# A change to a kernel

A Trainium2 kernel in Tile for eight cores. Each change is traced through the code before it is run; then its result is given, and at the end why.

## The inputs

From the reference program:

~~~python
kernel_name = 'mk_seq_postln_d1_jaxref_r4_c9e7ab'
_drawn_inputs = setup_float32
def setup_float32(seed: int=0):
    np.random.seed(seed)
    _w = jnp.asarray
    def _L0_attn_setup():
        import jax, jax.numpy as jnp
        import numpy as np
        B, T, D_MODEL, D_STATE = (8, 512, 256, 64)
        key = jax.random.key(0)
        ks = jax.random.split(key, 11)
        def lecun(k, shape):
            fan_in = shape[0]
            return jax.random.normal(k, shape, jnp.float32) / jnp.sqrt(jnp.float32(fan_in))
        return {'x': jax.random.normal(ks[0], (B, T, D_MODEL), jnp.float32), 'W_in': lecun(ks[1], (D_MODEL, D_STATE)), 'b_in': jnp.zeros((D_STATE,), jnp.float32), 'W_gate': lecun(ks[2], (D_MODEL, D_MODEL)), 'b_gate': jnp.zeros((D_MODEL,), jnp.float32), 'A': lecun(ks[3], (D_STATE, D_STATE)), 'Bm': lecun(ks[4], (D_STATE, D_STATE)), 'C': lecun(ks[5], (D_MODEL, D_STATE)), 'D': lecun(ks[6], (D_MODEL, D_STATE)), 'W_out': lecun(ks[7], (D_MODEL, D_MODEL)), 'b_out': jnp.zeros((D_MODEL,), jnp.float32)}
    _L0_attn_in = _L0_attn_setup()
    def _L0_ffn_setup():
        import jax, jax.numpy as jnp
        import numpy as np
        def _binarize(w):
            alpha = jax.lax.stop_gradient(jnp.mean(jnp.abs(w), axis=1, keepdims=True))
            bw = alpha * jnp.sign(w)
            return w + jax.lax.stop_gradient(bw - w)
        key = jax.random.key(0)
        k1, k2, k3, k4, k5 = jax.random.split(key, 5)
        D, H = (256, 1024)
        x = jax.random.normal(k1, (64, 196, D), dtype=jnp.float32)
        w1 = jax.random.normal(k2, (H, D), dtype=jnp.float32) * 0.02
        b1 = jax.random.normal(k3, (H,), dtype=jnp.float32) * 0.02
        w2 = jax.random.normal(k4, (D, H), dtype=jnp.float32) * 0.02
        b2 = jax.random.normal(k5, (D,), dtype=jnp.float32) * 0.02
        return {'x': x, 'w1': w1, 'b1': b1, 'w2': w2, 'b2': b2}
    _L0_ffn_in = _L0_ffn_setup()
    _d = {'L0_attn_x': _L0_attn_in['x'], 'L0_attn_W_in': _L0_attn_in['W_in'], 'L0_attn_b_in': _L0_attn_in['b_in'], 'L0_attn_W_gate': _L0_attn_in['W_gate'], 'L0_attn_b_gate': _L0_attn_in['b_gate'], 'L0_attn_A': _L0_attn_in['A'], 'L0_attn_Bm': _L0_attn_in['Bm'], 'L0_attn_C': _L0_attn_in['C'], 'L0_attn_D': _L0_attn_in['D'], 'L0_attn_W_out': _L0_attn_in['W_out'], 'L0_attn_b_out': _L0_attn_in['b_out'], 'L0_ffn_w1': _L0_ffn_in['w1'], 'L0_ffn_b1': _L0_ffn_in['b1'], 'L0_ffn_w2': _L0_ffn_in['w2'], 'L0_ffn_b2': _L0_ffn_in['b2']}
    _x0 = _d['L0_attn_x']
    _d['L0_attn_x'] = jax.random.normal(jax.random.fold_in(jax.random.key(0), 1), (2, 4096, 256), dtype=_x0.dtype)
    del _x0
    return _d
def setup_float32(seed=0):
    import zlib
    import numpy as np
    out = dict(_drawn_inputs(seed))
    spreads = {'L0_attn_b_in': (0.0, 0.52), 'L0_attn_b_gate': (0.0, 0.727), 'L0_attn_b_out': (0.0, 0.1)}
    factors = {'L0_ffn_b1': 8.0, 'L0_ffn_b2': 2.923}
    for name, (base, spread) in spreads.items():
        noise = np.random.default_rng([zlib.crc32(name.encode()), seed]).standard_normal(out[name].shape)
        drawn = base * np.exp(spread * noise) if base else spread * noise
        out[name] = jnp.asarray(drawn.astype(out[name].dtype))
    for name, factor in factors.items():
        out[name] = (out[name] * factor).astype(out[name].dtype)
    return out
def setup_inputs():
    return {k: jnp.asarray(v).astype(jnp.bfloat16) for k, v in setup_float32(0).items()}
~~~

## The kernel

This version passes the check below.

~~~python
import ml_dtypes
import numpy as np
import concourse.bass as bass
import concourse.tile as tile
from concourse import mybir
from concourse.libnrt import PhysicalAddress, logical_to_physical_core_id
from concourse.masks import make_identity
from concourse.replica_groups import get_dma_mask_from_physical
BF = mybir.dt.bfloat16
F16 = mybir.dt.float16
F32 = mybir.dt.float32
AF = mybir.ActivationFunctionType
OP = mybir.AluOpType
AX = mybir.AxisListType
NT = 1024
L = 8
C = 128
HC = 3
WARM = 18
HALF = 64
UC = HALF + HC
EPS = 1e-5
TOL = 2.0 ** -7
BIG = 3e38
NDUMMY = 4
PIECES = ((0, 2), (2, 4), (4, 5), (5, 6), (6, 7), (7, 8))
def input_shard_spec():
    return {}
def kernel(tc, ins, outs):
    nc = tc.nc
    x = ins["L0_attn_x"]
    xf = x[:, :, :].rearrange("b t d -> (b t) d")
    of = outs[0][:, :, :].rearrange("b t d -> (b t) d")
    pid = nc.sync.partition_id()
    live = np.ones(8, np.float32)
    live[[0, 4]] = 0.0
    mtab = nc.inline_tensor(np.repeat(live[:, None], 64, 1))
    hal = HC * L
    ht = np.zeros((8, hal, hal + L * UC), np.float32)
    ht[:, :, 0:hal] = live[:, None, None] * np.eye(hal)
    mr = np.ones((8, 2, L, UC), np.float32)
    mr[:, 0, :, 0:HC] = live[:, None, None]
    ht[:, 0:2, hal:] = mr.reshape(8, 2, L * UC)
    htab = nc.inline_tensor(ht.astype(ml_dtypes.bfloat16))
    ftab = nc.inline_tensor(-np.eye(8, 1, dtype=np.float32))
    with tc.sbuf_pool(name="k", bufs=1) as kp, tc.psum_pool(name="ps", bufs=1) as pp, \
            tc.sbuf_pool(name="wk", bufs=4) as wk, tc.manual_schedule():
        body(tc, nc, ins, xf, of, pid, ftab, mtab, htab, kp, pp, wk)
def body(tc, nc, ins, xf, of, pid, ftab, mtab, htab, kp, pp, wk):
    def rows(nme):
        return ins[nme][:, :].rearrange("(k p) s -> p k s", p=128)
    def sb(shape, name, dt=BF):
        return kp.tile(shape, dt, name=name)
    win = sb([128, 2, 64], "win")
    w1 = sb([128, 8, 256], "w1")
    bm = sb([64, 64], "bm")
    am = sb([64, 64], "am")
    nc.scalar.dma_start(out=win[:], in_=rows("L0_attn_W_in"))
    nc.scalar.dma_start(out=bm[:], in_=ins["L0_attn_Bm"][:, :])
    nc.scalar.dma_start(out=am[:], in_=ins["L0_attn_A"][:, :])
    hm_t = sb([HC * L, HC * L + L * UC], "hm_t")
    pid_a = nc.scalar.partition_id()
    nc.scalar.dma_start(out=hm_t[:], in_=htab[bass.ds(pid_a, 1), :, :].rearrange("o p q -> (o p) q"))
    hd = hm_t[:, 0:HC * L]
    mrow = hm_t[0:2, HC * L:].rearrange("p (j c) -> p j c", j=L)
    ident = sb([128, 128], "ident")
    make_identity(nc, ident[:])
    bsel = sb([128, 2], "bsel")
    nc.gpsimd.memset(bsel[:], 0.0)
    for hf in range(2):
        nc.gpsimd.dma_start(out=bsel[hf * 64:hf * 64 + 64, hf:hf + 1], in_=ins["L0_attn_b_in"][:].unsqueeze(1))
    mask = sb([64, 1], "mask", F32)
    xs = sb([128, L, 256], "xs")
    xh = sb([HC * L, 256], "xh")
    xsrc = xf[bass.ds(pid * NT, NT), :].rearrange("(p j) d -> p j d", p=128)
    hbase = ((pid + 7) % 8) * NT + (NT - HC * L)
    nc.sync.dma_start(out=xs[:, 6:8, :], in_=xsrc[:, 6:8, :])
    nc.sync.dma_start(out=xh[:], in_=xf[bass.ds(hbase, HC * L), :])
    nc.sync.dma_start(out=xs[:, 0:3, :], in_=xsrc[:, 0:3, :])
    nc.sync.dma_start(out=xs[:, 3:6, :], in_=xsrc[:, 3:6, :])
    wg = sb([128, 2, 256], "wg")
    cdr = sb([128, 2, 2, 64], "cdr")
    wo = sb([128, 2, 256], "wo")
    w2 = sb([128, 2, 1024], "w2")
    nc.sync.dma_start(out=mask[:], in_=mtab[bass.ds(pid, 1), :].rearrange("o p -> p o"))
    nc.sync.dma_start(out=w1[:], in_=rows("L0_ffn_w1"))
    nc.sync.dma_start(out=w2[:], in_=rows("L0_ffn_w2"))
    nc.sync.dma_start(out=wo[:], in_=rows("L0_attn_W_out"))
    first = sb([1, 1], "first", F32)
    nc.sync.dma_start(out=first[:], in_=ftab[bass.ds(pid, 1), :])
    brow = sb([10, 128], "brow")
    bb = sb([128, 512], "bb")
    nc.gpsimd.dma_start(out=brow[0:2, :], in_=ins["L0_attn_b_gate"][:].rearrange("(k p) -> k p", p=128))
    nc.gpsimd.dma_start(out=brow[2:10, :], in_=ins["L0_ffn_b1"][:].rearrange("(k p) -> k p", p=128))
    nc.gpsimd.dma_start(out=bb[:, 0:256], in_=ins["L0_attn_b_out"][:].unsqueeze(0).broadcast_to([128, 256]))
    nc.gpsimd.dma_start(out=bb[:, 256:512], in_=ins["L0_ffn_b2"][:].unsqueeze(0).broadcast_to([128, 256]))
    scr = sb([128, 512], "scr")
    nc.vector.memset(scr[:], 0.0)
    tiny = sb([128, 8], "tiny", F32)
    nc.scalar.activation(tiny[:, 0:1], scr[:, 0:1], AF.Gelu)
    nc.scalar.dma_start(out=wg[:], in_=rows("L0_attn_W_gate"))
    nc.scalar.dma_start(out=cdr[:, 0, :, :], in_=rows("L0_attn_C"))
    nc.scalar.dma_start(out=cdr[:, 1, :, :], in_=rows("L0_attn_D"))
    bd = sb([128, 2, 128], "bd")
    nc.vector.memset(bd[:], 0.0)
    wbz = sb([128, 2, 2, 128], "wbz")
    nc.vector.memset(wbz[:], 0.0)
    cdz = sb([128, 2, 2, 256], "cdz")
    winz = sb([128, 2, 2, 128], "winz")
    nc.vector.memset(winz[:], 0.0)
    ident2 = sb([128, 128], "ident2")
    nc.gpsimd.tensor_scalar(ident2[:], ident[:], 2.0, None, OP.mult)
    dd = sb([128, 16], "dd", F32)
    nc.vector.memset(dd[:], 0.0)
    swp = sb([128, 128], "swp", F16)
    nc.gpsimd.tensor_copy(swp[:, 0:64], ident[:, 64:128])
    nc.gpsimd.tensor_copy(swp[:, 64:128], ident[:, 0:64])
    mhalf = sb([128, 2], "mhalf", F32)
    nc.vector.memset(mhalf[:], -0.5)
    nc.gpsimd.memset(cdz[:], 0.0)
    warm = pp.tile([128, 512], F32, name="warm", tag="P3")
    def dummy(n):
        for _ in range(n):
            nc.tensor.matmul(warm[:], scr[:, 0:128], scr[:], start=True, stop=True)
    dummy(NDUMMY)
    winT = sb([64, 2, 128], "winT")
    pw = pp.tile([64, 2, 128], BF, name="pwin", tag="a0")
    for k in range(2):
        nc.tensor.transpose(pw[:, k, :], win[:, k, :], ident[:])
    nc.vector.tensor_copy(winT[:], pw[:])
    dummy(1)
    pwb = pp.tile([128, 2, 64], F32, name="pwb", tag="a1")
    for k in range(2):
        nc.tensor.matmul(pwb[:, k, :], winT[:, k, :], bm[:], start=(k == 0), stop=(k == 1), skip_group_check=True)
    for hf in range(2):
        nc.vector.tensor_copy(bd[hf * 64:hf * 64 + 64, 0, hf * 64:hf * 64 + 64], bm[:])
    dummy(1)
    brb = sb([2, 128], "brb")
    pbb = pp.tile([2, 128], F32, name="pbb", tag="P0")
    nc.tensor.matmul(pbb[:], bsel[:], bd[:, 0, :], start=True, stop=True)
    for hf in range(2):
        nc.vector.tensor_copy(wbz[:, hf, :, hf * 64:hf * 64 + 64], pwb[:])
    nc.vector.tensor_copy(brb[:], pbb[:])
    dummy(1)
    bi32 = sb([128, 1], "bi32", F32)
    for hf in range(2):
        nc.gpsimd.tensor_copy(bd[hf * 64:hf * 64 + 64, 1, hf * 64:hf * 64 + 64], am[:])
    for hf in range(2):
        nc.gpsimd.tensor_copy(winz[:, hf, :, hf * 64:hf * 64 + 64], win[:])
        nc.gpsimd.tensor_copy(bi32[hf * 64:hf * 64 + 64, :], bsel[hf * 64:hf * 64 + 64, hf:hf + 1])
    xT = sb([128, 2, L, C + HC], "xT")
    us = sb([128, L, UC], "us")
    hx = {}
    def xtr_pe(a, b):
        hx[a] = pp.tile([128, 2, b - a, 128], BF, name="ptx", tag={6: "a0", 0: "a1", 3: "P1"}[a])
        for k in range(2):
            for j in range(a, b):
                nc.tensor.transpose(hx[a][:, k, j - a, :], xs[:, j, k * 128:(k + 1) * 128], ident[:])
    def xtr_ev(a, b):
        nc.vector.tensor_copy(xT[:, :, a:b, HC:], hx[a][:])
    def umm(a, b, tag):
        pu = pp.tile([128, b - a, UC], F32, name="pu", tag=tag)
        for k in range(2):
            for hf in range(2):
                nc.tensor.matmul(pu[:], winz[:, hf, k, :], xT[:, k, a:b, hf * HALF:hf * HALF + UC],
                                 start=(k == 0 and hf == 0), stop=(k == 1 and hf == 1))
        nc.vector.tensor_scalar(us[:, a:b, :], pu[:], bi32[:], None, OP.add)
    def umask(a, b):
        nc.vector.tensor_scalar(us[0:64, a:b, 0:HC], us[0:64, a:b, 0:HC], mask[0:64, :], None, OP.mult)
    hw = [sb([128, L, HALF], f"h{q}", F16) for q in range(HC + 1)]
    hm = hw[HC]
    pvs = [None] * (HC + 1)
    START = HC * L - WARM
    def vdir(q, a, b, first):
        if first:
            pvs[q] = pp.tile([128, L, HALF], F32, name="pv", tag=f"v{q % 2}")
        o = pvs[q][:, a:b, :]
        for k in range(2):
            for hf in range(2):
                c0 = hf * HALF + q
                nc.tensor.matmul(o, wbz[:, hf, k, :], xT[:, k, a:b, c0:c0 + HALF], start=(first and k == 0 and hf == 0), stop=False, skip_group_check=True)
        nc.tensor.matmul(o, brb[:], mrow[:, a:b, q:q + HALF], start=False, stop=False, skip_group_check=True)
    def vmm(q, a, b, first):
        if first:
            pvs[q] = pp.tile([128, L, HALF], F32, name="pv", tag=f"v{q % 2}")
        nc.tensor.matmul(pvs[q][:, a:b, :], bd[:, 0, :], us[:, a:b, q:q + HALF], start=first, stop=False, skip_group_check=True)
    def step(s, pre=()):
        q, j = s // L, s % L
        if s > START:
            prev = hw[(s - 1) // L][:, (s - 1) % L, :]
            nc.tensor.matmul(pvs[q][:, j, :], bd[:, 1, :], prev, start=False, stop=(j == L - 1), skip_group_check=True)
        for f in pre:
            f()
        nc.scalar.activation(hw[q][:, j, :], pvs[q][:, j, :], AF.Tanh)
    b32 = sb([128, 10], "b32", F32)
    cd = sb([128, 2, 2, 2, 64], "cd")
    woh = sb([128, 2, 256], "woh")
    tg = sb([128, 2, L, C], "tg")
    qx = sb([128, 2, L, C], "qx")
    x2b = sb([128, L, 256], "x2b")
    sw1T = sb([128, 2, 1024], "sw1T")
    bw2T = sb([128, 8, 256], "bw2T")
    junk = sb([128, 256], "junk")
    s1 = sb([128, 8, 256], "s1")
    s2 = sb([128, 2, 1024], "s2")
    a1 = sb([128, 8], "a1", F32)
    a2 = sb([128, 2, 4], "a2", F32)
    a2s = sb([128, 2], "a2s", F32)
    bbh = sb([128, 256], "bbh")
    Ps = [None] * 4
    def kw(tag):
        d = pp.tile([128, 512], F32, name="kw", tag=tag)
        nc.tensor.matmul(d[:], scr[:, 0:128], scr[:], start=True, stop=True)
    def f_bias():
        pbt = pp.tile([128, 10], BF, name="pbt", tag="a0")
        nc.tensor.transpose(pbt[:], brow[:], ident[0:10, 0:10])
        nc.vector.tensor_scalar(b32[:, 0:2], pbt[:, 0:2], 0.5, None, OP.mult)
        nc.vector.tensor_copy(b32[:, 2:10], pbt[:, 2:10])
    def f_cdup():
        for dup in range(2):
            nc.gpsimd.tensor_copy(cd[:, :, :, dup, :], cdr[:])
    def f_cd():
        pc = pp.tile([128, 2, 256], BF, name="pc", tag="a1")
        for i in range(2):
            for m in range(2):
                nc.tensor.transpose(pc[:, i, m * 128:m * 128 + 128], cd[:, i, m, :, :].rearrange("p a s -> p (a s)"), ident[:])
        for hf in range(2):
            nc.vector.tensor_copy(cdz[hf * 64:hf * 64 + 64, :, hf, :], pc[hf * 64:hf * 64 + 64, :, :])
    gt = {}
    def f_gate(g, m, k, tag):
        gs = slice(g * 4, g * 4 + 4)
        if k == 0:
            gt[g, m] = pp.tile([128, 4, C], F32, name="pg", tag=tag)
        nc.tensor.matmul(gt[g, m][:], wg[:, k, m * 128:m * 128 + 128], xT[:, k, gs, HC:], start=(k == 0), stop=(k == 1))
    def f_gact(g, m, h):
        js = slice(g * 4 + h * 2, g * 4 + h * 2 + 2)
        nc.scalar.activation(tg[:, m, js, :], gt[g, m][:, h * 2:h * 2 + 2, :], AF.Tanh, bias=b32[:, m:m + 1], scale=0.5)
    tm = sb([128, 2, L, C], "tm")
    def f_qx(g, m):
        gs = slice(g * 4, g * 4 + 4)
        nc.vector.tensor_scalar(tm[:, m, gs, :], tg[:, m, gs, :], -1.0, None, OP.add)
        nc.gpsimd.tensor_tensor(qx[:, m, gs, :], tm[:, m, gs, :], xT[:, m, gs, HC:], OP.mult)
    def f_x2b(j):
        nc.gpsimd.tensor_tensor(x2b[:, j, :], xs[:, j, :], bbh[:], OP.add)
    def f_woh():
        nc.vector.tensor_scalar(woh[:], wo[:], 0.5, None, OP.mult)
    def f_P(p):
        Ps[p] = pp.tile([128, 2, 2, 128], F32, name="P", tag=f"P{p}")
        for m in range(2):
            for hf in range(2):
                nc.tensor.matmul(Ps[p][:, m, :, hf * 64:hf * 64 + 64], cdz[:, 1, hf, m * 128:m * 128 + 128],
                                 us[:, 2 * p:2 * p + 2, HC:], start=(m == 0 and hf == 0), stop=False, skip_group_check=True)
    def f_sgn(dst, src):
        nc.vector.tensor_scalar(dst, src, BIG, 1.0, OP.mult, OP.min)
    def f_abs1s(t):
        nc.scalar.activation(junk[:], w1[:, t, :], AF.Abs, scale=1.0 / 256, accum_out=a1[:, t:t + 1])
    def f_abs2(k, t):
        nc.scalar.activation(junk[:], w2[:, k, t * 256:t * 256 + 256], AF.Abs, scale=1.0 / 1024, accum_out=a2[:, k, t:t + 1])
    def f_abs2v(t):
        nc.vector.tensor_reduce(a2[:, 1, t:t + 1], w2[:, 1, t * 256:t * 256 + 256], AX.X, OP.add, apply_absolute_value=True)
    def f_a2(k):
        nc.vector.tensor_reduce(a2s[:, k:k + 1], a2[:, k, :], AX.X, OP.add)
        if k == 1:
            nc.vector.tensor_scalar(a2s[:, 1:2], a2s[:, 1:2], 1.0 / 1024, None, OP.mult)
    def f_scale2(k):
        nc.vector.tensor_scalar(s2[:, k, :], s2[:, k, :], -1.0, a2s[:, k:k + 1], OP.max, OP.mult)
    def f_w1T(k, hh, tag):
        pw = pp.tile([128, 4, 128], BF, name="pw", tag=tag)
        for t in range(4):
            nc.tensor.transpose(pw[:, t, :], s1[:, hh * 4 + t, k * 128:k * 128 + 128], ident[:])
        nc.vector.tensor_scalar(sw1T[:, k, hh * 512:hh * 512 + 512].rearrange("p (t f) -> p t f", t=4), pw[:], -1.0, None, OP.max)
    def f_w2T(k, hh, tag, ev=nc.vector.tensor_copy):
        pw = pp.tile([128, 4, 128], BF, name="pw", tag=tag)
        for t in range(4):
            nc.tensor.transpose(pw[:, t, :], s2[:, k, (hh * 4 + t) * 128:(hh * 4 + t) * 128 + 128], ident[:])
        ev(bw2T[:, hh * 4:hh * 4 + 4, k * 128:k * 128 + 128], pw[:])
    def f_bb():
        nc.vector.tensor_scalar(bbh[:], bb[:, 0:256], 0.5, None, OP.mult)
    fill = {s: [] for s in range(START, (HC + 1) * L)}
    def at(s, f, *a):
        fill[START + s].append(lambda: f(*a))
    at(0, vdir, 1, 6, 8, True)
    at(0, xtr_pe, 3, 6)
    at(0, xtr_ev, 3, 6)
    at(1, vdir, 1, 0, 3, False)
    at(1, f_sgn, s1[:], w1[:])
    at(2, vdir, 1, 3, 6, False)
    at(2, f_bias)
    at(2, f_bb)
    at(2, f_cdup)
    at(3, umm, 3, 6, "P0")
    at(3, umask, 3, 6)
    at(4, umm, 6, 8, "P3")
    at(4, f_gate, 0, 0, 0, "P1")
    at(5, f_gate, 0, 0, 1, "P1")
    at(5, umm, 0, 3, "P0")
    at(5, umask, 0, 3)
    at(5, umask, 6, 8)
    at(6, f_gate, 0, 1, 0, "P2")
    at(6, f_w1T, 0, 0, "a0")
    at(7, f_gate, 0, 1, 1, "P2")
    at(7, vmm, 2, 0, 8, True)
    at(8, f_cd)
    at(8, f_gate, 1, 0, 0, "P1")
    at(9, f_gate, 1, 0, 1, "P1")
    at(9, f_w1T, 1, 0, "a0")
    at(9, f_sgn, s2[:], w2[:])
    at(10, f_gate, 1, 1, 0, "P2")
    at(10, f_P, 0)
    at(10, f_qx, 0, 0)
    at(10, f_qx, 0, 1)
    at(11, f_gate, 1, 1, 1, "P2")
    for j in range(4):
        at(10 + j // 2, f_abs2v, j)
    at(12, f_w1T, 0, 1, "a0")
    at(12, f_a2, 1)
    at(12, f_P, 3)
    at(12, f_qx, 1, 0)
    at(13, f_w1T, 1, 1, "a1")
    at(13, f_scale2, 1)
    at(14, f_P, 1)
    at(14, f_qx, 1, 1)
    at(14, f_woh)
    at(15, vmm, 3, 0, 8, True)
    at(15, f_P, 2)
    at(16, f_w2T, 1, 0, "a0")
    at(17, f_w2T, 1, 1, "a1")
    for t, s in enumerate((3, 4, 5)):
        at(s, f_abs1s, t)
    gl = [(0, 0, 6), (0, 1, 8), (1, 0, 10), (1, 1, 12)]
    for g, m, s in gl:
        at(s, f_gact, g, m, 0)
        at(s + 1, f_gact, g, m, 1)
    for t in range(4):
        at(14 + t, f_abs2, 0, t)
    for j in range(8):
        at((3, 4, 5, 6, 11, 11, 14, 14)[j], f_x2b, j)
    x1 = sb([128, L, 256], "x1")
    x1b = sb([128, L, 256], "x1b")
    x1T = sb([128, 2, L, 128], "x1T")
    evs = [sb([128, 8, (b - a) * 256 + (4 if a == 0 else 0)], f"ev{a}") for a, b in PIECES]
    nc.gpsimd.memset(evs[0][:, :, 2 * 256:], 0.0)
    T = {}
    def stats(srcs):
        n = len(srcs)
        st = wk.tile([128, 2, 6], F32, name="st")
        mv = wk.tile([128, 2, 2], F32, name="mv")
        rs = wk.tile([128, 2], F32, name="rs")
        for i in range(n):
            nc.vector.bn_stats(st[:, i, :], srcs[i])
        for i in range(n):
            nc.vector.bn_aggr(mv[:, i, :], st[:, i, :])
        nc.vector.tensor_scalar(rs[:, 0:n], mv[:, 0:n, 1], EPS, None, OP.add)
        nc.gpsimd.tensor_tensor(rs[:, 0:n], rs[:, 0:n], mhalf[:, 0:n], OP.pow)
        return mv, rs
    def negb(mv, rs, n):
        nb = wk.tile([128, 2], F32, name="nb")
        nc.vector.scalar_tensor_tensor(nb[:, 0:n], mv[:, 0:n, 0], -1.0, rs[:, 0:n], OP.mult, OP.mult)
        return nb
    def norms(dsts, srcs, mv, rs, eng, nb=None):
        n = len(srcs)
        if eng is nc.scalar and nb is None:
            nb = negb(mv, rs, n)
        for i in range(n):
            if eng is nc.vector:
                nc.vector.tensor_scalar(dsts[i], srcs[i], mv[:, i, 0:1], rs[:, i:i + 1], OP.subtract, OP.mult)
            else:
                nc.scalar.activation(dsts[i], srcs[i], AF.Identity, bias=nb[:, i:i + 1], scale=rs[:, i:i + 1])
    def S1(p):
        j = 2 * p
        for m in range(2):
            for hf in range(2):
                nc.tensor.matmul(Ps[p][:, m, :, hf * 64:hf * 64 + 64], cdz[:, 0, hf, m * 128:m * 128 + 128],
                                 hm[:, j:j + 2, :], start=False, stop=(m == 1 and hf == 1), skip_group_check=True)
    def E1(p):
        e = wk.tile([128, 2, 2, 128], BF, name="e")
        nc.vector.scalar_tensor_tensor(e[:], tg[:, :, 2 * p:2 * p + 2, :], 1.0, Ps[p][:], OP.add, OP.mult)
        T["e", p] = e
    def E2(p, eng=None):
        (eng or nc.vector).tensor_tensor(T["e", p][:], T["e", p][:], qx[:, :, 2 * p:2 * p + 2, :], OP.subtract)
    def PR(j):
        return Ps[j // 2][:, j % 2, :, :].rearrange("p a b -> p (a b)")
    def S2r(p, i):
        pr = PR(2 * p + i)
        nc.tensor.matmul(pr, ident2[:], x2b[:, 2 * p + i, :], start=(i == 0), stop=False, skip_group_check=True)
        for k in range(2):
            nc.tensor.matmul(pr, T["e", p][:, k, i, :], woh[:, k, :], start=False, stop=(i == 1 and k == 1), skip_group_check=True)
    def S2s(p):
        T["s1", p] = stats([PR(2 * p), PR(2 * p + 1)])
    def S2(p):
        S2r(p, 0)
        S2r(p, 1)
        S2s(p)
    def S3(p, eng, nb=None):
        norms([x1[:, 2 * p, :], x1[:, 2 * p + 1, :]], [PR(2 * p), PR(2 * p + 1)], *T["s1", p], eng, nb)
    def S3b(j):
        nc.gpsimd.tensor_tensor(x1b[:, j, :], x1[:, j, :], bb[:, 256:512], OP.add)
    def S4(p, ev, tag="a1"):
        px = pp.tile([128, 2, 2, 128], BF, name="px", tag=tag)
        for i in range(2):
            for k in range(2):
                nc.tensor.transpose(px[:, k, i, :], x1[:, 2 * p + i, k * 128:k * 128 + 128], ident[:])
        ev(x1T[:, :, 2 * p:2 * p + 2, :], px[:])
    def F1(i, t):
        a, b = PIECES[i]
        if t == 0:
            T["ge", i] = wk.tile([128, 8, 2, 128], BF, name="ge", bufs=3)
        ph = pp.tile([128, b - a, 128], F32, name="ph", tag=("v0", "v1", "a0")[t % 3])
        for k in range(2):
            nc.tensor.matmul(ph[:], sw1T[:, k, t * 128:t * 128 + 128], x1T[:, k, a:b, :], start=(k == 0), stop=(k == 1))
        nc.scalar.activation(T["ge", i][:, t, 0:b - a, :], ph[:], AF.Gelu, bias=b32[:, 2 + t:3 + t], scale=a1[:, t:t + 1])
    def F2(i, t):
        a, b = PIECES[i]
        if t == 0:
            T["po", i] = pp.tile([128, 2, 256], F32, name="po", tag=f"P{i % 4}")
            for j in range(a, b):
                nc.tensor.matmul(T["po", i][:, j - a, :], ident[:], x1b[:, j, :], start=(j == a), stop=False, skip_group_check=True)
        for j in range(a, b):
            nc.tensor.matmul(T["po", i][:, j - a, :], T["ge", i][:, t, j - a, :], bw2T[:, t, :],
                             start=False, stop=(t == 7), skip_group_check=True)
    def F3s(i):
        a, b = PIECES[i]
        T["s2", i] = stats([T["po", i][:, j - a, :] for j in range(a, b)])
    def F3(i, eng=None):
        a, b = PIECES[i]
        src = [T["po", i][:, j - a, :] for j in range(a, b)]
        norms([evs[i][:, 0, k * 256:k * 256 + 256] for k in range(b - a)], src, *T["s2", i], eng or nc.vector)
    root0 = pid == 0
    def send(cc, i):
        a, b = PIECES[i]
        ev = evs[i]
        for arm in tc.SwitchCoreId([mybir.EngineType.Pool], n=128):
            r = arm.logical % 8
            def phys(rank):
                return logical_to_physical_core_id(arm.logical - r + rank, arm.node_id_4)
            root = phys(0)
            pa = PhysicalAddress.from_phys(root)
            if r == 0:
                cc.wait_entry_barrier(synchronizes=[ev[:]])
                tot = sum(bin(get_dma_mask_from_physical(phys(s), root)).count("1") for s in range(1, 8))
                cc.wait_inc(cc.sems[i], tot, acquire=[ev[:]])
            else:
                cc.remote_dma(ev[:, r, :], ev[:, 0, :], remote_sem=cc.sems[i], pid=pa.pnc, routing_id=pa.rid,
                              dma_engine_mask=get_dma_mask_from_physical(int(arm) % 128, root))
        dst = of.rearrange("(s p j) d -> p s (j d)", s=8, p=128)[:, :, a * 256:b * 256]
        nc.sync.dma_start(out=dst, in_=ev[:, :, 0:(b - a) * 256], cond=root0)
    PW = (PIECES[0][1] - PIECES[0][0]) * 256
    pay = evs[0][:, :, PW:PW + 4].bitcast(F16)
    gap = sb([128, HALF - 1], "gap", F16)
    sw = sb([128, 8], "sw", F16)
    dm = sb([128, 1], "dm", BF)
    flag = sb([1, 1], "flag", F32)
    flagi = sb([1, 1], "flagi", mybir.dt.int32)
    def boundary():
        nc.gpsimd.tensor_tensor(gap[:], hw[HC - 1][:, L - 1, 1:HALF], hm[:, L - 1, 0:HALF - 1], OP.subtract)
        nc.gpsimd.tensor_copy(pay[:, 0, 1:2], hm[:, L - 1, HALF - 1:HALF])
        nc.gpsimd.tensor_copy(pay[:, 0, 2:3], hw[HC - 1][:, L - 1, 0:1])
        nc.vector.tensor_reduce(pay[:, 0, 0:1], gap[:], AX.X, OP.max, apply_absolute_value=True)
    def verdict_a():
        psw = pp.tile([128, 8], F32, name="psw", tag="a1")
        nc.tensor.matmul(psw[:], swp[:], pay[:, :, 2], start=True, stop=True)
        nc.vector.tensor_copy(dd[:, 0:8], pay[:, :, 0])
        nc.vector.tensor_tensor(dd[0:64, 8:16], pay[0:64, :, 1], psw[0:64, :], OP.subtract)
        for a, b in ((0, 3), (4, 7)):
            nc.vector.tensor_tensor(dd[64:128, 8 + a:8 + b], pay[64:128, a:b, 1], psw[64:128, a + 1:b + 1], OP.subtract)
        nc.vector.tensor_reduce(dm[:], dd[:], AX.X, OP.max, apply_absolute_value=True)
    def verdict_b():
        pdm = pp.tile([1, 128], BF, name="pdm", tag="a1")
        nc.tensor.transpose(pdm[:], dm[:], ident[:])
        nc.vector.tensor_reduce(flag[:], pdm[:], AX.X, OP.max)
        nc.vector.tensor_scalar(flag[:], flag[:], TOL, None, OP.is_le)
        nc.vector.tensor_scalar(flag[:], flag[:], -1.0, first[:], OP.add, OP.mult)
        nc.vector.tensor_copy(flagi[:], flag[:])
    def exact():
        xq = sb([128, 2, 256], "xq")
        xqT = sb([128, 2, 2, 128], "xqT")
        uq = sb([128, 128], "uq")
        hq = sb([128, 129], "hq", F16)
        tq = sb([128, 2, 128], "tq")
        eq = sb([128, 2, 128], "eq")
        mq = sb([128, 2, 128], "mq")
        xb = sb([128, 256], "xb")
        y1 = sb([128, 256], "y1")
        y1T = sb([128, 2, 128], "y1T")
        gq = sb([128, 8, 128], "gq")
        yo = sb([128, 2, 256], "yo")
        sq = sb([128, 6], "sq", F32)
        vq = sb([128, 2], "vq", F32)
        rq = sb([128, 1], "rq", F32)
        def ln(dst, src):
            nc.vector.bn_stats(sq[:], src)
            nc.vector.bn_aggr(vq[:], sq[:])
            nc.vector.tensor_scalar(rq[:], vq[:, 1:2], EPS, None, OP.add)
            nc.gpsimd.tensor_tensor(rq[:], rq[:], mhalf[:, 0:1], OP.pow)
            nc.vector.tensor_scalar(dst, src, vq[:, 0:1], rq[:], OP.subtract, OP.mult)
        nc.vector.memset(hq[:], 0.0)
        with tc.For_i(0, 4096, 128) as i:
            for hf in range(2):
                nc.sync.dma_start(out=xq[:, hf, :], in_=xf[bass.ds(i + hf * 4096, 128), :])
            px = pp.tile([128, 2, 2, 128], BF, name="qpx", tag="a0")
            for k in range(2):
                for hf in range(2):
                    nc.tensor.transpose(px[:, k, hf, :], xq[:, hf, k * 128:k * 128 + 128], ident[:])
            nc.vector.tensor_copy(xqT[:], px[:])
            pu = pp.tile([128, 128], F32, name="qpu", tag="a1")
            for k in range(2):
                for hf in range(2):
                    nc.tensor.matmul(pu[:], winz[:, hf, k, :], xqT[:, k, hf, :],
                                     start=(k == 0 and hf == 0), stop=(k == 1 and hf == 1))
            nc.vector.tensor_scalar(uq[:], pu[:], bi32[:], None, OP.add)
            pv = pp.tile([128, 128], F32, name="qpv", tag="v0")
            nc.tensor.matmul(pv[:], bd[:, 0, :], uq[:], start=True, stop=False, skip_group_check=True)
            for t in range(128):
                nc.tensor.matmul(pv[:, t:t + 1], bd[:, 1, :], hq[:, t:t + 1], start=False, stop=(t == 127), skip_group_check=True)
                nc.scalar.activation(hq[:, t + 1:t + 2], pv[:, t:t + 1], AF.Tanh)
            for hf in range(2):
                pg = pp.tile([128, 2, 128], F32, name="qpg", tag="P0")
                pd = pp.tile([128, 2, 128], F32, name="qpd", tag="P1")
                for m in range(2):
                    ms = slice(m * 128, m * 128 + 128)
                    for k in range(2):
                        nc.tensor.matmul(pg[:, m, :], wg[:, k, ms], xqT[:, k, hf, :], start=(k == 0), stop=(k == 1))
                    nc.scalar.activation(tq[:, m, :], pg[:, m, :], AF.Tanh, bias=b32[:, m:m + 1], scale=0.5)
                    nc.tensor.matmul(pd[:, m, :], cdz[:, 1, hf, ms], uq[:], start=True, stop=False)
                    nc.tensor.matmul(pd[:, m, :], cdz[:, 0, hf, ms], hq[:, 1:129], start=False, stop=True)
                nc.vector.scalar_tensor_tensor(eq[:], tq[:], 1.0, pd[:], OP.add, OP.mult)
                nc.vector.scalar_tensor_tensor(mq[:], tq[:], -1.0, xqT[:, :, hf, :], OP.add, OP.mult)
                nc.vector.tensor_tensor(eq[:], eq[:], mq[:], OP.subtract)
                nc.vector.tensor_tensor(xb[:], xq[:, hf, :], bbh[:], OP.add)
                pr = pp.tile([128, 256], F32, name="qpr", tag="P2")
                nc.tensor.matmul(pr[:], ident2[:], xb[:], start=True, stop=False)
                for k in range(2):
                    nc.tensor.matmul(pr[:], eq[:, k, :], woh[:, k, :], start=False, stop=(k == 1))
                ln(y1[:], pr[:])
                py = pp.tile([128, 2, 128], BF, name="qpy", tag="a0")
                for k in range(2):
                    nc.tensor.transpose(py[:, k, :], y1[:, k * 128:k * 128 + 128], ident[:])
                nc.vector.tensor_copy(y1T[:], py[:])
                for t in range(8):
                    ph = pp.tile([128, 128], F32, name="qph", tag=("v1", "P3")[t % 2])
                    for k in range(2):
                        nc.tensor.matmul(ph[:], sw1T[:, k, t * 128:t * 128 + 128], y1T[:, k, :], start=(k == 0), stop=(k == 1))
                    nc.scalar.activation(gq[:, t, :], ph[:], AF.Gelu, bias=b32[:, 2 + t:3 + t], scale=a1[:, t:t + 1])
                nc.vector.tensor_tensor(xb[:], y1[:], bb[:, 256:512], OP.add)
                po = pp.tile([128, 256], F32, name="qpo", tag="P2")
                nc.tensor.matmul(po[:], ident[:], xb[:], start=True, stop=False)
                for t in range(8):
                    nc.tensor.matmul(po[:], gq[:, t, :], bw2T[:, t, :], start=False, stop=(t == 7))
                ln(yo[:, hf, :], po[:])
                nc.sync.dma_start(out=of[bass.ds(i + hf * 4096, 128), :], in_=yo[:, hf, :])
            nc.vector.tensor_copy(hq[:, 0:1], hq[:, 128:129])
    xtr_pe(6, 8)
    xtr_ev(6, 8)
    phx = pp.tile([128, 2, HC * L], BF, name="phx", tag="P2")
    for k in range(2):
        nc.tensor.transpose(phx[:, k, :], xh[:, k * 128:(k + 1) * 128], hd)
    nc.vector.tensor_copy(xT[:, :, :, 0:HC], phx[:].rearrange("p k (c j) -> p k j c", j=L))
    vdir(0, 6, 8, True)
    xtr_pe(0, 3)
    xtr_ev(0, 3)
    for s in range(START, HC * L):
        step(s)
        for f in fill[s]:
            f()
    NP = len(PIECES)
    with tc.collective(replica_groups=[list(range(8))], shared_outs=[e[:] for e in evs], sems=NP) as cc:
        ffn = [[("F1", 0, t)] for t in range(8)]
        for i in range(1, NP + 1):
            for t in range(8):
                ffn.append(([("F1", i, t)] if i < NP else []) + [("F2", i - 1, t)])
            ffn[-1].append(("F3s", i - 1))
            if i > 1:
                ffn[-1] += [("F3", i - 2), ("S", i - 2)]
        ffn.append([("F3", NP - 1), ("S", NP - 1)])
        def run(n):
            for _ in range(n):
                for it in ffn.pop(0) if ffn else ():
                    if it[0] == "F1":
                        F1(*it[1:])
                    elif it[0] == "F2":
                        F2(*it[1:])
                    elif it[0] == "F3s":
                        F3s(it[1])
                    elif it[0] == "F3":
                        F3(it[1], nc.scalar if it[1] == NP - 2 else nc.vector)
                    else:
                        send(cc, it[1])
        base = HC * L
        AC, VC = nc.scalar.copy, nc.vector.tensor_copy
        f_a2(0)
        f_scale2(0)
        step(base)
        f_abs1s(3)
        step(base + 1)
        f_abs1s(4)
        S1(0)
        E1(0)
        E2(0)
        step(base + 2)
        f_abs1s(5)
        step(base + 3)
        f_abs1s(6)
        S1(1)
        step(base + 4)
        f_abs1s(7)
        S2r(0, 0)
        E1(1)
        step(base + 5)
        S2r(0, 1)
        S2s(0)
        E2(1)
        step(base + 6)
        S1(2)
        S2r(1, 0)
        step(base + 7)
        boundary()
        S2r(1, 1)
        S1(3)
        f_w2T(0, 0, "a0", nc.scalar.copy)
        E1(2)
        nb0 = negb(*T["s1", 0], 2)
        S3(0, nc.scalar, nb0)
        E2(2)
        S2s(1)
        f_w2T(0, 1, "a1", nc.scalar.copy)
        S4(0, AC)
        E1(3)
        E2(3)
        S2r(2, 0)
        S2r(2, 1)
        S3(1, nc.vector)
        run(4)
        S2s(2)
        S2r(3, 0)
        S2r(3, 1)
        S4(1, VC)
        S2s(3)
        S3(2, nc.vector)
        S3b(0)
        S3b(1)
        run(4)
        S3(3, nc.vector)
        S3b(2)
        S3b(3)
        run(2)
        S4(2, VC)
        S3b(4)
        S3b(5)
        run(2)
        S4(3, VC)
        S3b(6)
        S3b(7)
        while len(ffn) > 9:
            run(1)
        verdict_a()
        while ffn:
            run(1)
        verdict_b()
    with tc.If(nc.values_load(flagi[:], min_val=0, max_val=1) != 0):
        exact()
~~~

## The check

Each version is built for the chip and then run in the instruction-level simulator with its race detector on. The run must end, and the outputs must be finite and agree with the reference within bounds. A version can fail by a data race, a semaphore race, a deadlock, NaN or inf, wrong values, a read of memory that it has not written, or a refusal by the build. The simulator fills memory that was never written with NaN and refuses most reads of bytes that still belong to an earlier tile. Tile gives a tile its slot at its first write; tiles of one tag take their slots in the order in which the code first writes them, while other ready work may be reordered; a deadlock over slots is found when the kernel is built.

## Change 1, to the kernel above

~~~diff
--- before.py
+++ after.py
@@ -170,11 +170,19 @@
     hw = [sb([128, L, HALF], f"h{q}", F16) for q in range(HC + 1)]
     hm = hw[HC]
     pvs = [None] * (HC + 1)
+    pvb = None
     START = HC * L - WARM
-    def vdir(q, a, b, first):
+    def PV(q, a):
+        return pvb if q == 1 and a >= 3 else pvs[q]
+    def vdir(q, a, b, first, tag=None):
+        nonlocal pvb
         if first:
-            pvs[q] = pp.tile([128, L, HALF], F32, name="pv", tag=f"v{q % 2}")
-        o = pvs[q][:, a:b, :]
+            tl = pp.tile([128, L, HALF], F32, name="pv", tag=tag or f"v{q % 2}")
+            if tag:
+                pvb = tl
+            else:
+                pvs[q] = tl
+        o = PV(q, a)[:, a:b, :]
         for k in range(2):
             for hf in range(2):
                 c0 = hf * HALF + q
@@ -184,14 +192,12 @@
         if first:
             pvs[q] = pp.tile([128, L, HALF], F32, name="pv", tag=f"v{q % 2}")
         nc.tensor.matmul(pvs[q][:, a:b, :], bd[:, 0, :], us[:, a:b, q:q + HALF], start=first, stop=False, skip_group_check=True)
-    def step(s, pre=()):
+    def step(s):
         q, j = s // L, s % L
         if s > START:
             prev = hw[(s - 1) // L][:, (s - 1) % L, :]
-            nc.tensor.matmul(pvs[q][:, j, :], bd[:, 1, :], prev, start=False, stop=(j == L - 1), skip_group_check=True)
-        for f in pre:
-            f()
-        nc.scalar.activation(hw[q][:, j, :], pvs[q][:, j, :], AF.Tanh)
+            nc.tensor.matmul(PV(q, j)[:, j, :], bd[:, 1, :], prev, start=False, stop=(j == L - 1), skip_group_check=True)
+        nc.scalar.activation(hw[q][:, j, :], PV(q, j)[:, j, :], AF.Tanh)
     b32 = sb([128, 10], "b32", F32)
     cd = sb([128, 2, 2, 2, 64], "cd")
     woh = sb([128, 2, 256], "woh")
@@ -264,11 +270,14 @@
             nc.vector.tensor_scalar(a2s[:, 1:2], a2s[:, 1:2], 1.0 / 1024, None, OP.mult)
     def f_scale2(k):
         nc.vector.tensor_scalar(s2[:, k, :], s2[:, k, :], -1.0, a2s[:, k:k + 1], OP.max, OP.mult)
-    def f_w1T(k, hh, tag):
+    def f_scale1(hh):
+        for t in range(hh * 4, hh * 4 + 4):
+            nc.vector.tensor_scalar(s1[:, t, :], s1[:, t, :], -1.0, a1[:, t:t + 1], OP.max, OP.mult)
+    def f_w1T(k, hh, tag, ev=nc.vector.tensor_copy):
         pw = pp.tile([128, 4, 128], BF, name="pw", tag=tag)
         for t in range(4):
             nc.tensor.transpose(pw[:, t, :], s1[:, hh * 4 + t, k * 128:k * 128 + 128], ident[:])
-        nc.vector.tensor_scalar(sw1T[:, k, hh * 512:hh * 512 + 512].rearrange("p (t f) -> p t f", t=4), pw[:], -1.0, None, OP.max)
+        ev(sw1T[:, k, hh * 512:hh * 512 + 512].rearrange("p (t f) -> p t f", t=4), pw[:])
     def f_w2T(k, hh, tag, ev=nc.vector.tensor_copy):
         pw = pp.tile([128, 4, 128], BF, name="pw", tag=tag)
         for t in range(4):
@@ -279,62 +288,60 @@
     fill = {s: [] for s in range(START, (HC + 1) * L)}
     def at(s, f, *a):
         fill[START + s].append(lambda: f(*a))
-    at(0, vdir, 1, 6, 8, True)
-    at(0, xtr_pe, 3, 6)
-    at(0, xtr_ev, 3, 6)
-    at(1, vdir, 1, 0, 3, False)
+    at(0, vdir, 1, 6, 8, True, "P3")
+    at(1, vdir, 1, 0, 3, True)
     at(1, f_sgn, s1[:], w1[:])
     at(2, vdir, 1, 3, 6, False)
-    at(2, f_bias)
-    at(2, f_bb)
     at(2, f_cdup)
     at(3, umm, 3, 6, "P0")
+    at(3, f_bias)
+    at(3, f_bb)
     at(3, umask, 3, 6)
-    at(4, umm, 6, 8, "P3")
+    at(4, umm, 6, 8, "P2")
     at(4, f_gate, 0, 0, 0, "P1")
-    at(5, f_gate, 0, 0, 1, "P1")
     at(5, umm, 0, 3, "P0")
     at(5, umask, 0, 3)
     at(5, umask, 6, 8)
-    at(6, f_gate, 0, 1, 0, "P2")
-    at(6, f_w1T, 0, 0, "a0")
-    at(7, f_gate, 0, 1, 1, "P2")
-    at(7, vmm, 2, 0, 8, True)
-    at(8, f_cd)
-    at(8, f_gate, 1, 0, 0, "P1")
-    at(9, f_gate, 1, 0, 1, "P1")
-    at(9, f_w1T, 1, 0, "a0")
-    at(9, f_sgn, s2[:], w2[:])
-    at(10, f_gate, 1, 1, 0, "P2")
-    at(10, f_P, 0)
-    at(10, f_qx, 0, 0)
-    at(10, f_qx, 0, 1)
-    at(11, f_gate, 1, 1, 1, "P2")
+    at(5, f_scale1, 0)
+    at(6, f_gate, 0, 0, 1, "P1")
+    at(7, f_gate, 0, 1, 0, "P2")
+    at(7, f_w1T, 0, 0, "a0")
+    at(8, f_gate, 0, 1, 1, "P2")
+    at(8, vmm, 2, 0, 8, True)
+    at(9, f_cd)
+    at(10, f_gate, 1, 0, 0, "P1")
+    at(10, f_w1T, 1, 0, "a0")
+    at(10, f_sgn, s2[:], w2[:])
+    at(11, f_gate, 1, 0, 1, "P1")
+    at(11, f_P, 0)
+    at(11, f_qx, 0, 0)
+    at(11, f_qx, 0, 1)
+    at(12, f_gate, 1, 1, 0, "P2")
+    at(12, f_P, 3)
+    at(13, f_gate, 1, 1, 1, "P2")
+    at(13, kw, "a0")
     for j in range(4):
-        at(10 + j // 2, f_abs2v, j)
-    at(12, f_w1T, 0, 1, "a0")
-    at(12, f_a2, 1)
-    at(12, f_P, 3)
-    at(12, f_qx, 1, 0)
-    at(13, f_w1T, 1, 1, "a1")
-    at(13, f_scale2, 1)
+        at(12 + j // 2, f_abs2v, j)
     at(14, f_P, 1)
-    at(14, f_qx, 1, 1)
-    at(14, f_woh)
-    at(15, vmm, 3, 0, 8, True)
-    at(15, f_P, 2)
-    at(16, f_w2T, 1, 0, "a0")
-    at(17, f_w2T, 1, 1, "a1")
-    for t, s in enumerate((3, 4, 5)):
+    at(14, vmm, 3, 0, 8, True)
+    at(14, f_qx, 1, 0)
+    at(15, kw, "a1")
+    at(15, f_a2, 1)
+    at(15, f_scale2, 1)
+    at(16, f_P, 2)
+    at(16, kw, "a1")
+    at(16, f_qx, 1, 1)
+    at(16, f_woh)
+    at(17, kw, "a0")
+    at(17, f_scale1, 1)
+    for t, s in enumerate((2, 3, 4, 5, 6, 15, 16, 17)):
         at(s, f_abs1s, t)
-    gl = [(0, 0, 6), (0, 1, 8), (1, 0, 10), (1, 1, 12)]
+    gl = [(0, 0, 7), (0, 1, 9), (1, 0, 11), (1, 1, 13)]
     for g, m, s in gl:
         at(s, f_gact, g, m, 0)
         at(s + 1, f_gact, g, m, 1)
-    for t in range(4):
-        at(14 + t, f_abs2, 0, t)
     for j in range(8):
-        at((3, 4, 5, 6, 11, 11, 14, 14)[j], f_x2b, j)
+        at((3, 4, 5, 6, 12, 12, 16, 16)[j], f_x2b, j)
     x1 = sb([128, L, 256], "x1")
     x1b = sb([128, L, 256], "x1b")
     x1T = sb([128, 2, L, 128], "x1T")
@@ -408,7 +415,7 @@
         ph = pp.tile([128, b - a, 128], F32, name="ph", tag=("v0", "v1", "a0")[t % 3])
         for k in range(2):
             nc.tensor.matmul(ph[:], sw1T[:, k, t * 128:t * 128 + 128], x1T[:, k, a:b, :], start=(k == 0), stop=(k == 1))
-        nc.scalar.activation(T["ge", i][:, t, 0:b - a, :], ph[:], AF.Gelu, bias=b32[:, 2 + t:3 + t], scale=a1[:, t:t + 1])
+        nc.scalar.activation(T["ge", i][:, t, 0:b - a, :], ph[:], AF.Gelu, bias=b32[:, 2 + t:3 + t])
     def F2(i, t):
         a, b = PIECES[i]
         if t == 0:
@@ -540,7 +547,7 @@
                     ph = pp.tile([128, 128], F32, name="qph", tag=("v1", "P3")[t % 2])
                     for k in range(2):
                         nc.tensor.matmul(ph[:], sw1T[:, k, t * 128:t * 128 + 128], y1T[:, k, :], start=(k == 0), stop=(k == 1))
-                    nc.scalar.activation(gq[:, t, :], ph[:], AF.Gelu, bias=b32[:, 2 + t:3 + t], scale=a1[:, t:t + 1])
+                    nc.scalar.activation(gq[:, t, :], ph[:], AF.Gelu, bias=b32[:, 2 + t:3 + t])
                 nc.vector.tensor_tensor(xb[:], y1[:], bb[:, 256:512], OP.add)
                 po = pp.tile([128, 256], F32, name="qpo", tag="P2")
                 nc.tensor.matmul(po[:], ident[:], xb[:], start=True, stop=False)
@@ -555,9 +562,11 @@
     for k in range(2):
         nc.tensor.transpose(phx[:, k, :], xh[:, k * 128:(k + 1) * 128], hd)
     nc.vector.tensor_copy(xT[:, :, :, 0:HC], phx[:].rearrange("p k (c j) -> p k j c", j=L))
-    vdir(0, 6, 8, True)
     xtr_pe(0, 3)
     xtr_ev(0, 3)
+    vdir(0, 6, 8, True)
+    xtr_pe(3, 6)
+    xtr_ev(3, 6)
     for s in range(START, HC * L):
         step(s)
         for f in fill[s]:
@@ -587,43 +596,46 @@
                         send(cc, it[1])
         base = HC * L
         AC, VC = nc.scalar.copy, nc.vector.tensor_copy
-        f_a2(0)
-        f_scale2(0)
         step(base)
-        f_abs1s(3)
+        f_abs2(0, 0)
+        kw("a1")
         step(base + 1)
-        f_abs1s(4)
+        f_abs2(0, 1)
+        f_w1T(0, 1, "a0")
+        step(base + 2)
+        f_abs2(0, 2)
         S1(0)
         E1(0)
         E2(0)
-        step(base + 2)
-        f_abs1s(5)
         step(base + 3)
-        f_abs1s(6)
+        f_abs2(0, 3)
+        f_w1T(1, 1, "a1")
+        step(base + 4)
         S1(1)
-        step(base + 4)
-        f_abs1s(7)
+        kw("a0")
+        E1(1)
+        E2(1)
+        step(base + 5)
         S2r(0, 0)
-        E1(1)
-        step(base + 5)
+        step(base + 6)
         S2r(0, 1)
         S2s(0)
-        E2(1)
-        step(base + 6)
+        step(base + 7)
         S1(2)
+        for hh in range(2):
+            f_w2T(1, hh, f"a{hh}", nc.scalar.copy)
         S2r(1, 0)
-        step(base + 7)
-        boundary()
         S2r(1, 1)
         S1(3)
-        f_w2T(0, 0, "a0", nc.scalar.copy)
         E1(2)
         nb0 = negb(*T["s1", 0], 2)
+        E2(2)
+        f_a2(0)
+        f_scale2(0)
+        S2s(1)
         S3(0, nc.scalar, nb0)
-        E2(2)
-        S2s(1)
-        f_w2T(0, 1, "a1", nc.scalar.copy)
-        S4(0, AC)
+        S4(0, AC, "a0")
+        boundary()
         E1(3)
         E2(3)
         S2r(2, 0)
@@ -634,6 +646,8 @@
         S2r(3, 0)
         S2r(3, 1)
         S4(1, VC)
+        for hh in range(2):
+            f_w2T(0, hh, f"a{hh}")
         S2s(3)
         S3(2, nc.vector)
         S3b(0)
~~~

### Trace

1. Hunks in order.
- `PV`, `pvb`, `vdir(..., tag=None)`: splits the q=1 pre-activations over two PSUM tiles, columns 0:3 in tag v1 and columns 3:8 in a tagged tile.
- `step`: drops `pre` and reads and writes through `PV(q, j)`.
- `f_scale1(hh)`: new; VectorE rewrites `s1[:, t, :]` using `a1[:, t:t + 1]`.
- `f_w1T`: evacuates by a plain copy instead of a max.
- Fill table: moves umm (6:8 goes from P3 to P2), gates, `f_P`, kw, `f_w1T`, `f_abs1s`, gact and x2b to other steps.
- `F1` and `exact`: Gelu loses `scale=a1[...]`.
- Prologue: `xtr_pe(3, 6)` is hoisted, and `vdir(0, ...)` now follows `xtr_ev(0, 3)`.
- Collective part: the order of abs2, w1T, w2T, S1, S2r, S4 and boundary changes over tags a0 and a1.

2. Split of q=1. START = 24 - 18 = 6, so `at(k)` runs after step 6+k. After step 6, `vdir(1, 6, 8, True, "P3")` sets `pvb`, and `PV(1, 6)` returns it. After step 7, `vdir(1, 0, 3, True)` sets `pvs[1]` in v1. After step 8, `vdir(1, 3, 6, False)` writes `pvb[:, 3:6]` without start. Does that accumulate on stale data? The Trainium skill's PSUM page says `first_mm` clears the bits of the whole bank over the written quadrants, and a later flagless matmul overwrites where the bit is clear. The start for 6:8 cleared the bank and set bits only on its own columns, so 3:6 overwrites first and adds afterwards.

3. Is each q=1 column present before its step? Steps 8, 9 and 10 (j=0..2) read `pvs[1]`, filled after step 7. Steps 11 to 15 (j=3..7) read `pvb`, filled by step 8's list. The xT columns 3:6 come from `xtr_ev(3, 6)` before the loop, and `vdir(0, 6, 8, True)` follows both the halo copy and `xtr_ev(6, 8)`. The sources are all written first.

4. Slots, as a possible build deadlock.
- P3: warm is done; `pvb` is last touched at step 15; `f_P(3)` at(12) comes after step 18.
- P2: phx is evicted, pu(6:8) at 4, gate(0,1) at 7-8 with its last gact at 10, gate(1,1) from 12 with its last gact at 14, `f_P(2)` at 16.
- P1: hx[3] is evicted in the prologue, gate(0,0) at 4 with gact at 7 and 8, gate(1,0) at 10 with gact at 11 and 12, `f_P(1)` at 14.
- P0: two pu tiles at 3 and 5, then `f_P(0)` at 11.
- v0: `pvs[0]` ends at step 7; vmm(2) is at 8. v1: `pvs[1]` ends at step 10; vmm(3) is at 14.
Every old tile's last access precedes the new tile's first write, so no cycle shows here.

5. `f_scale1(0)`: who writes `a1[:, 0:4]` before it? The call is `at(5, f_scale1, 0)`. The writers come from `for t, s in enumerate((2, 3, 4, 5, 6, 15, 16, 17)): at(s, f_abs1s, t)`, so t=0 is at 2, t=1 at 3, t=2 at 4 and t=3 at 5. Columns 0, 1 and 2 are in earlier lists.

6. Column 3 shares list `fill[11]` with its reader, so the order inside the list decides. `fill[START + s].append(...)` appends, and `for f in fill[s]: f()` runs in append order. In source order the appends to `fill[11]` are umm(0,3), umask(0,3), umask(6,8), `f_scale1(0)`, then `f_abs1s(3)` from the later loop, then x2b(2). The reader is therefore emitted ahead of the writer.

7. Could anything else have filled `a1[:, 3:4]`? `a1 = sb([128, 8], "a1", F32)` has no memset, and the sole writer is `accum_out=a1[:, t:t + 1]` in `f_abs1s`. The moved kernel lines contain no earlier call with t=3. Could dependency tracking invert the pair? It derives dependencies from emission order: the VectorE read comes first and the ScalarE write second, which is a write-after-read. That edge holds the write behind the read. So the last of the four `tensor_scalar` instructions, t=3, takes its pointer scalar from four bytes per partition that no instruction has written. Those bytes hold the NaN fill.

8. Before the change the only consumers of a1 were the Gelu scales in `F1` and `exact`, far later, so placing the abs loop at the end of the table did no harm. The new early reader is what exposes the order.

9. `f_scale1(1)` is at 17 and reads columns 4..7. The writers are t=4 at 6, t=5 at 15, t=6 at 16 and t=7 at 17. The list for 17 appends kw, `f_scale1(1)`, then `f_abs1s(7)`. Column 7 repeats the fault, twelve steps later.

10. Spread of the first one: `s1[:, 3, :]` becomes max(s1, -1) times an unwritten scalar, then `f_w1T(0, 0, "a0")` at 7 transposes it into sw1T and the FFN consumes it. Had the value been present, moving the scale ahead of the matmul would be sound: a1 is per row of w1, which is the partition of s1, and positive scaling commutes with the product apart from bf16 rounding.

11. Remaining new order.
- `f_bb` is at 3 ahead of x2b(0) in the same list, since its append comes first.
- `f_a2(1)` at 15 follows abs2v at 12 and 13; `f_scale2(1)` follows it, and s2 is signed at 10.
- `f_qx(0, 1)` at 11 follows gact at 9 and 10; `f_qx(1, 1)` at 16 follows 13 and 14.
- `f_a2(0)` and `f_scale2(0)` follow all four `f_abs2(0, t)`, and `f_w2T(0, hh)` is emitted before the first F2.
- `f_w1T(0/1, 1)` follows `f_scale1(1)`; those tiles carry the column 7 fault onward.
None of these adds an earlier fault.

12. Forecast. Build-time slot order looks satisfiable, so the run should start. The first fault met is the read of `a1[:, 3:4]` after step 11, certain on every schedule because emission order makes the write wait for the read. The later column 7 read is the same kind. NaN in s1 would only be its consequence, so the nearest class is a read of memory never written.

Verdict before the run: it reads memory that it has not written, or goes out of bounds (chance of passing: 3 in 100).

### Result

The version read memory that it had not written, or went out of bounds.

~~~text
concourse.bass_interp.WorkerFailure: Worker process crashed during simulation: 1 (exit code 1), 2 (exit code 1), 3 (exit code 1), 4 (exit code 1), 5 (exit code 1), 6 (exit code 1), 7 (exit code 1), 8 (exit code 1)
Worker 1 raised RuntimeError: Attempt to read data for sbuf tensor a1_225 (id: 53) accessed memory that's uninitialized
(The other workers' errors are in this exception's `raised`, and on stderr.)
~~~

## Trying a fix

Steps 6 and 7 found this fault: tensor a1_225 is `a1`, read uninitialized by `f_scale1(0)` at column 3. Step 9 names the same slip for column 7. Both `f_scale1` appends must follow the `f_abs1s` loop, keeping the planned steps 5 and 17.

~~~diff
--- before.py
+++ after.py
@@ -303,5 +303,4 @@
     at(5, umask, 0, 3)
     at(5, umask, 6, 8)
-    at(5, f_scale1, 0)
     at(6, f_gate, 0, 0, 1, "P1")
     at(7, f_gate, 0, 1, 0, "P2")
@@ -334,7 +333,8 @@
     at(16, f_woh)
     at(17, kw, "a0")
-    at(17, f_scale1, 1)
     for t, s in enumerate((2, 3, 4, 5, 6, 15, 16, 17)):
         at(s, f_abs1s, t)
+    at(5, f_scale1, 0)
+    at(17, f_scale1, 1)
     gl = [(0, 0, 7), (0, 1, 9), (1, 0, 11), (1, 1, 13)]
     for g, m, s in gl:
~~~

All four columns of each half are now written before their reader, and `f_w1T` still comes later, at 7, 10 and after `step(base + 1)`. No tile or slot is added. VectorE now waits for the ScalarE sum of the same list, which needs nothing from the scaling, so no cycle arises. What remains is a hidden fault in the reordered tail or the bf16 rounding of the scaled weights; both look unlikely. Chance of passing: 90 in 100.

The patched version passed the check.

The run confirms that the appends in the new order pass; the patched version was not run on a chip. It cures the fault: both scales keep steps 5 and 17 and wait only for sums they need, and no part of the change is given up. No run tested either move alone, so the move at 17 is not proven by itself. The message names the tensor `a1_225`, not column 3; that column is the code's likely reading.

## Why change 1 failed

The deciding rule comes from the code: `at` appends and the loops run each list in that order, so append order within a fill list is program order, and Tile takes its dependencies from program order. A shared step number gives none. Before the change no reader of `a1` stood in the table, so the place of the abs loop in the source did not matter.

A chip would be harmed too (not run): the code orders the read first, so the sign tiles for t=3 and t=7 are scaled by leftover SBUF bytes, and the later accumulation never corrects them.

The trace in hindsight. The forecast was right. Steps 6 and 7 decided it and hold: the first lists the appends to `fill[11]`, the second closes the escapes.

Two details of step 1 are false. It lists kw among the calls the fill table moves, but the kernel before the change defines `kw` and never calls it, so those calls are new. It also lists umm among the calls moved to other steps, but the three umm calls keep steps 3, 4 and 5, and only the tag of 6:8 changes. Nothing in the forecast rests on either.

Step 9's second fault, column 7 at 17, is absent from the patched version, since `f_scale1(1)` is now appended after `f_abs1s(7)`.

Step 4 listed no accesses for tags a0 and a1. The patched version leaves their order as the change made it and builds, so no slot deadlock was hidden there. Its pass also bears out, for the simulator, steps 2 and 3 on the split of q=1.

To carry over. When a change adds an earlier consumer of a value produced from a table of deferred calls, list the appends to the shared slot in source order and check that the producer is appended before the consumer, not merely given the same slot number.
